# Window count products on the tensor engine: contraction split into two row tiles

A Trainium2 kernel in raw Bass, reviewed for correctness before it was run.

## The reference

~~~python
import numpy as np
import jax
import jax.numpy as jnp
def _softmax(x, axis=-1):
    return jax.nn.softmax(x, axis=axis)
def _gelu(x):
    return jax.nn.gelu(x, approximate=True)
def _silu(x):
    return jax.nn.silu(x)
def _sigmoid(x):
    return jax.nn.sigmoid(x)
def _layernorm(x, axis=-1, eps=1e-05):
    m = jnp.mean(x, axis=axis, keepdims=True)
    v = jnp.var(x, axis=axis, keepdims=True)
    return (x - m) / jnp.sqrt(v + eps)
def _scatter_add(tgt, idx, src, axis=0):
    return tgt.at[idx].add(src)
def _segment_sum(src, seg, n):
    return jax.ops.segment_sum(src, seg, n)
kernel_name = 'mk_gnn_preln_d4_gnn_r8_87c4cf'
def setup_inputs(seed: int=0):
    np.random.seed(seed)
    _w = jnp.asarray
    def _rec_inputs():
        import jax
        import jax.numpy as jnp
        _gk = jax.random.key(seed)
        x = -0.000202 + 1 * jax.random.normal(jax.random.fold_in(_gk, 1), (6250, 128), jnp.float32)
        _s = jax.random.randint(jax.random.fold_in(_gk, 2), (100000,), 0, 6250, jnp.int32)
        _d = jax.random.randint(jax.random.fold_in(_gk, 3), (100000,), 0, 6250, jnp.int32)
        _loop = jnp.arange(6250, dtype=jnp.int32)
        src = jnp.concatenate([_s, _d, _loop])
        dst = jnp.concatenate([_d, _s, _loop])
        _o = jnp.argsort(dst, stable=True)
        src = src[_o]
        dst = dst[_o]
        edge_attr_128 = -6.74381e-05 + 0.999835 * jax.random.normal(jax.random.fold_in(_gk, 13), (206250, 128), jnp.float32)
        edge_attr_2 = -0.000414295 + 0.999828 * jax.random.normal(jax.random.fold_in(_gk, 14), (206250, 2), jnp.float32)
        edge_weight = jax.random.uniform(jax.random.fold_in(_gk, 16), (206250,), jnp.float32, 0.0, 1)
        return (x, src, dst, edge_attr_128, edge_attr_2, edge_weight)
    x, src, dst, edge_attr_128, edge_attr_2, edge_weight = _rec_inputs()
    def _L0_gnn_setup():
        import jax, jax.numpy as jnp
        import numpy as np
        N_NODES = 6250
        key = jax.random.key(seed)
        k1, k2, k3, k4 = jax.random.split(key, 4)
        features = jax.random.normal(k1, (N_NODES, 128), dtype=jnp.float32)
        edge_weight = jax.random.uniform(k2, (100000,), dtype=jnp.float32)
        edge_src = jax.random.randint(k3, (100000,), 0, N_NODES, dtype=jnp.int64)
        edge_dst = jax.random.randint(k4, (100000,), 0, N_NODES, dtype=jnp.int64)
        return {'features': features, 'edge_weight': edge_weight, 'edge_src': edge_src, 'edge_dst': edge_dst}
    _L0_gnn_all = _L0_gnn_setup()
    _L0_gnn_in = {k: v for k, v in _L0_gnn_all.items() if k in ()}
    del _L0_gnn_all
    def _L1_gnn_setup():
        import jax, jax.numpy as jnp
        import numpy as np
        N_NODES = 6250
        N_EDGES = 100000
        IN_DIM = 128
        OUT_DIM = 128
        EDGE_DIM = 2
        LN_EPS = 1e-05
        key = jax.random.key(seed)
        ks = jax.random.split(key, 8)
        s = lambda fan_in: 1.0 / np.sqrt(fan_in)
        x = jax.random.normal(ks[0], (N_NODES, IN_DIM), dtype=jnp.float32)
        edge_attr = jax.random.normal(ks[1], (N_EDGES, EDGE_DIM), dtype=jnp.float32)
        mW1 = jax.random.normal(ks[2], (2 * IN_DIM + EDGE_DIM, OUT_DIM), dtype=jnp.float32) * s(2 * IN_DIM + EDGE_DIM)
        mb1 = jnp.zeros((OUT_DIM,), jnp.float32)
        mW2 = jax.random.normal(ks[3], (OUT_DIM, OUT_DIM), dtype=jnp.float32) * s(OUT_DIM)
        mb2 = jnp.zeros((OUT_DIM,), jnp.float32)
        uW1 = jax.random.normal(ks[4], (IN_DIM + OUT_DIM, OUT_DIM), dtype=jnp.float32) * s(IN_DIM + OUT_DIM)
        ub1 = jnp.zeros((OUT_DIM,), jnp.float32)
        uW2 = jax.random.normal(ks[5], (OUT_DIM, OUT_DIM), dtype=jnp.float32) * s(OUT_DIM)
        ub2 = jnp.zeros((OUT_DIM,), jnp.float32)
        gamma = jnp.ones((OUT_DIM,), jnp.float32)
        beta = jnp.zeros((OUT_DIM,), jnp.float32)
        edge_index = jax.random.randint(ks[6], (2, N_EDGES), 0, N_NODES, dtype=jnp.int64 if jax.config.jax_enable_x64 else jnp.int32)
        return {'x': x, 'edge_attr': edge_attr, 'mW1': mW1, 'mb1': mb1, 'mW2': mW2, 'mb2': mb2, 'uW1': uW1, 'ub1': ub1, 'uW2': uW2, 'ub2': ub2, 'gamma': gamma, 'beta': beta, 'edge_index': edge_index}
    _L1_gnn_all = _L1_gnn_setup()
    _L1_gnn_in = {k: v for k, v in _L1_gnn_all.items() if k in ('mW1', 'mb1', 'mW2', 'mb2', 'uW1', 'ub1', 'uW2', 'ub2', 'gamma', 'beta')}
    del _L1_gnn_all
    def _L2_gnn_setup():
        import jax, jax.numpy as jnp
        import numpy as np
        N_NODES = 6250
        N_EDGES = 100000
        HIDDEN = 128
        key = jax.random.key(seed)
        k1, k2, k3, k4, k5, k6 = jax.random.split(key, 6)
        stdv = 1.0 / np.sqrt(HIDDEN)
        h = jax.random.normal(k1, (N_NODES, HIDDEN), dtype=jnp.float32)
        edge_src = jax.random.randint(k2, (N_EDGES,), 0, N_NODES, dtype=jnp.int32)
        edge_dst = jax.random.randint(k3, (N_EDGES,), 0, N_NODES, dtype=jnp.int32)
        edge_val = jax.random.uniform(k4, (N_EDGES,), dtype=jnp.float32)
        weight = jax.random.uniform(k5, (HIDDEN, HIDDEN), dtype=jnp.float32, minval=-stdv, maxval=stdv)
        bias = jax.random.uniform(k6, (HIDDEN,), dtype=jnp.float32, minval=-stdv, maxval=stdv)
        return {'h': h, 'edge_src': edge_src, 'edge_dst': edge_dst, 'edge_val': edge_val, 'weight': weight, 'bias': bias}
    _L2_gnn_all = _L2_gnn_setup()
    _L2_gnn_in = {k: v for k, v in _L2_gnn_all.items() if k in ('weight', 'bias')}
    del _L2_gnn_all
    def _L3_gnn_setup():
        import jax, jax.numpy as jnp
        import numpy as np
        N = 12500
        E = 78125
        D = 128
        L = 3
        NUM_GRAPHS = 512
        LN_EPS = 1e-05
        def _layernorm(x, g, b):
            mu = jnp.mean(x, axis=-1, keepdims=True)
            var = jnp.mean(jnp.square(x - mu), axis=-1, keepdims=True)
            return (x - mu) * jax.lax.rsqrt(var + LN_EPS) * g + b
        key = jax.random.key(seed)
        ks = jax.random.split(key, 14)
        h = jax.random.normal(ks[0], (N, D), dtype=jnp.float32)
        h_edge_attr = jax.random.normal(ks[1], (E, D), dtype=jnp.float32)
        batch = jnp.sort(jax.random.randint(ks[2], (N,), 0, NUM_GRAPHS))
        edge_index = jax.random.randint(ks[3], (2, E), 0, N)
        s = 0.02
        W1 = jax.random.normal(ks[4], (L, D, D), dtype=jnp.float32) * s
        b1 = jnp.zeros((L, D), dtype=jnp.float32)
        g1 = jnp.ones((L, D), dtype=jnp.float32)
        be1 = jnp.zeros((L, D), dtype=jnp.float32)
        W2 = jax.random.normal(ks[5], (L, D, D), dtype=jnp.float32) * s
        b2 = jnp.zeros((L, D), dtype=jnp.float32)
        g2 = jnp.ones((L, D), dtype=jnp.float32)
        be2 = jnp.zeros((L, D), dtype=jnp.float32)
        return {'h': h, 'h_edge_attr': h_edge_attr, 'batch': batch, 'edge_index': edge_index, 'W1': W1, 'b1': b1, 'g1': g1, 'be1': be1, 'W2': W2, 'b2': b2, 'g2': g2, 'be2': be2}
    _L3_gnn_all = _L3_gnn_setup()
    _L3_gnn_in = {k: v for k, v in _L3_gnn_all.items() if k in ('W1', 'b1', 'g1', 'be1', 'W2', 'b2', 'g2', 'be2')}
    del _L3_gnn_all
    return {'x': x, 'src': src, 'dst': dst, 'edge_attr_128': edge_attr_128, 'edge_attr_2': edge_attr_2, 'edge_weight': edge_weight, 'L1_gnn_mW1': _L1_gnn_in['mW1'], 'L1_gnn_mb1': _L1_gnn_in['mb1'], 'L1_gnn_mW2': _L1_gnn_in['mW2'], 'L1_gnn_mb2': _L1_gnn_in['mb2'], 'L1_gnn_uW1': _L1_gnn_in['uW1'], 'L1_gnn_ub1': _L1_gnn_in['ub1'], 'L1_gnn_uW2': _L1_gnn_in['uW2'], 'L1_gnn_ub2': _L1_gnn_in['ub2'], 'L1_gnn_gamma': _L1_gnn_in['gamma'], 'L1_gnn_beta': _L1_gnn_in['beta'], 'L2_gnn_weight': _L2_gnn_in['weight'], 'L2_gnn_bias': _L2_gnn_in['bias'], 'L3_gnn_W1': _L3_gnn_in['W1'], 'L3_gnn_b1': _L3_gnn_in['b1'], 'L3_gnn_g1': _L3_gnn_in['g1'], 'L3_gnn_be1': _L3_gnn_in['be1'], 'L3_gnn_W2': _L3_gnn_in['W2'], 'L3_gnn_b2': _L3_gnn_in['b2'], 'L3_gnn_g2': _L3_gnn_in['g2'], 'L3_gnn_be2': _L3_gnn_in['be2']}
def reference(x, src, dst, edge_attr_128, edge_attr_2, edge_weight, L1_gnn_mW1, L1_gnn_mb1, L1_gnn_mW2, L1_gnn_mb2, L1_gnn_uW1, L1_gnn_ub1, L1_gnn_uW2, L1_gnn_ub2, L1_gnn_gamma, L1_gnn_beta, L2_gnn_weight, L2_gnn_bias, L3_gnn_W1, L3_gnn_b1, L3_gnn_g1, L3_gnn_be1, L3_gnn_W2, L3_gnn_b2, L3_gnn_g2, L3_gnn_be2):
    import jax
    import jax.numpy as jnp
    def _L0_gnn_ref(features, edge_weight, edge_src, edge_dst):
        import jax, jax.numpy as jnp
        import numpy as np
        N_NODES = 6250
        msgs = edge_weight[:, None] * features[edge_src]
        out = jax.ops.segment_sum(msgs, edge_dst, num_segments=N_NODES)
        return out
    def _L1_gnn_ref(x, edge_attr, mW1, mb1, mW2, mb2, uW1, ub1, uW2, ub2, gamma, beta, edge_index):
        import jax, jax.numpy as jnp
        import numpy as np
        N_NODES = 6250
        N_EDGES = 100000
        IN_DIM = 128
        OUT_DIM = 128
        EDGE_DIM = 2
        LN_EPS = 1e-05
        num_nodes = x.shape[0]
        src, dst = (edge_index[0], edge_index[1])
        msg_in = jnp.concatenate([x[src], x[dst], edge_attr], axis=-1)
        msgs = jnp.maximum(msg_in @ mW1 + mb1, 0.0) @ mW2 + mb2
        agg = jax.ops.segment_sum(msgs, dst, num_segments=num_nodes)
        cnt = jax.ops.segment_sum(jnp.ones((dst.shape[0],), x.dtype), dst, num_segments=num_nodes)
        agg = agg / jnp.clip(cnt, 1.0)[:, None]
        upd_in = jnp.concatenate([x, agg], axis=-1)
        upd = jnp.maximum(upd_in @ uW1 + ub1, 0.0) @ uW2 + ub2
        upd = upd + x
        mu = jnp.mean(upd, axis=-1, keepdims=True)
        var = jnp.mean(jnp.square(upd - mu), axis=-1, keepdims=True)
        return (upd - mu) * jax.lax.rsqrt(var + LN_EPS) * gamma + beta
    def _L2_gnn_ref(h, edge_src, edge_dst, edge_val, weight, bias):
        import jax, jax.numpy as jnp
        import numpy as np
        N_NODES = 6250
        N_EDGES = 100000
        HIDDEN = 128
        support = jnp.matmul(h, weight)
        msgs = edge_val[:, None] * support[edge_src]
        out = jax.ops.segment_sum(msgs, edge_dst, num_segments=N_NODES)
        out = out + bias
        out = jax.nn.relu(out)
        return out
    def _L3_gnn_ref(h, h_edge_attr, batch, edge_index, W1, b1, g1, be1, W2, b2, g2, be2):
        import jax, jax.numpy as jnp
        import numpy as np
        N = 12500
        E = 78125
        D = 128
        L = 3
        NUM_GRAPHS = 512
        LN_EPS = 1e-05
        def _layernorm(x, g, b):
            mu = jnp.mean(x, axis=-1, keepdims=True)
            var = jnp.mean(jnp.square(x - mu), axis=-1, keepdims=True)
            return (x - mu) * jax.lax.rsqrt(var + LN_EPS) * g + b
        src = edge_index[0]
        dst = edge_index[1]
        n = h.shape[0]
        for l in range(W1.shape[0]):
            msg = h[src] + h_edge_attr
            agg = jax.ops.segment_sum(msg, dst, num_segments=n)
            out = agg + h
            z = _layernorm(out @ W1[l].T + b1[l], g1[l], be1[l])
            z = jax.nn.gelu(z, approximate=False)
            z = _layernorm(z @ W2[l].T + b2[l], g2[l], be2[l])
            h = jax.nn.gelu(z + h, approximate=False)
        return h
    edge_index = jnp.stack([src, dst])
    batch0 = jnp.zeros((6250,), jnp.int32)
    h = jnp.maximum(_layernorm(x, axis=-1), 0.0)
    x = x + _L0_gnn_ref(h, edge_weight, src, dst)
    h = jnp.maximum(_layernorm(x, axis=-1), 0.0)
    x = x + _L1_gnn_ref(h, edge_attr_2, L1_gnn_mW1, L1_gnn_mb1, L1_gnn_mW2, L1_gnn_mb2, L1_gnn_uW1, L1_gnn_ub1, L1_gnn_uW2, L1_gnn_ub2, L1_gnn_gamma, L1_gnn_beta, edge_index)
    h = jnp.maximum(_layernorm(x, axis=-1), 0.0)
    x = x + _L2_gnn_ref(h, src, dst, edge_weight, L2_gnn_weight, L2_gnn_bias)
    h = jnp.maximum(_layernorm(x, axis=-1), 0.0)
    x = x + _L3_gnn_ref(h, edge_attr_128, batch0, edge_index, L3_gnn_W1, L3_gnn_b1, L3_gnn_g1, L3_gnn_be1, L3_gnn_W2, L3_gnn_b2, L3_gnn_g2, L3_gnn_be2)
    return x
_drawn_inputs = setup_inputs
def setup_inputs(seed=0):
    import zlib
    import numpy as np
    out = dict(_drawn_inputs(seed))
    spreads = {'L1_gnn_mb1': (0.0, 0.8),
     'L1_gnn_mb2': (0.0, 0.8),
     'L1_gnn_ub1': (0.0, 0.646),
     'L1_gnn_ub2': (0.0, 0.373),
     'L1_gnn_gamma': (1.0, 0.2),
     'L1_gnn_beta': (0.0, 0.416),
     'L3_gnn_b1': (0.0, 0.8),
     'L3_gnn_g1': (1.0, 0.2),
     'L3_gnn_be1': (0.0, 0.752),
     'L3_gnn_b2': (0.0, 0.1),
     'L3_gnn_g2': (1.0, 0.539),
     'L3_gnn_be2': (0.0, 0.48)}
    factors = {'edge_attr_2': 8.0, 'L2_gnn_bias': 8.0}
    for name, (base, spread) in spreads.items():
        noise = np.random.default_rng([zlib.crc32(name.encode()), seed]).standard_normal(out[name].shape)
        drawn = base * np.exp(spread * noise) if base else spread * noise
        out[name] = jnp.asarray(drawn.astype(out[name].dtype))
    for name, factor in factors.items():
        out[name] = (out[name] * factor).astype(out[name].dtype)
    return out
~~~

## The kernel before

This version passed the check below.

Parts that the change does not touch are left out, as marked.

~~~python
from contextlib import ExitStack
import concourse.bass as bass
from concourse import mybir
FP32 = mybir.dt.float32
I32 = mybir.dt.int32
ALU = mybir.AluOpType
ACT = mybir.ActivationFunctionType
ENG = mybir.EngineType
NODES = 6250
EDGES = 206250
F = 128
P = 128
BLOCKS = -(-NODES // P)
LAST = NODES - (BLOCKS - 1) * P
TILES = -(-EDGES // P)
TAIL = EDGES - (TILES - 1) * P
SG = -(-(TILES + BLOCKS - 1) // P)
TROWS = SG * P
STEPS = TROWS
U = 16
QUAD = 4
QUADS = U // QUAD
AHEAD = 2 * QUAD
BODIES = STEPS // U
SLOTS = 8
PARTS = 3
KA = 2 * PARTS * PARTS
STAGED = 1 + 4 * BODIES
EPS = 1e-5
FAR = 1 << 20
LAYERS = 3
CHUNK = 4
CHUNKS = BLOCKS // CHUNK
C1 = CHUNKS + 1
WN = 2
WCOLS = WN * BLOCKS
WPB = P // WN
WINDOWS = BLOCKS * WPB
WG = -(-WINDOWS // P)
QW = 4
RING = 4
GROUPS = WPB // QW
HW = 8
HOTS = WPB // HW
HSLOTS = 2
WPAD = 4 * -(-WCOLS // 4)
BF16 = mybir.dt.bfloat16
NP = BLOCKS * P
RUN = P + 1
SPECIAL = TROWS
assert BODIES * U == STEPS and CHUNKS * CHUNK + 1 == BLOCKS and CHUNKS % 2 == 0 and TROWS >= TILES
def build_gnn(nc, x, src, dst, weight, attr128, attr2, mW1, mb1, mW2, mb2, uW1, ub1, uW2, ub2, gamma, beta,
              W2g, bias2g, L3W1T, L3b1, L3g1, L3be1, L3W2T, L3b2, L3g2, L3be2, out):
    ctx = ExitStack()
    with ctx:
        def sb(name, shape, dt=FP32):
            return ctx.enter_context(nc.sbuf_tensor(name, shape, dt))
        def sem(name):
            return ctx.enter_context(nc.semaphore(name))
        src_rows = nc.dram_tensor("src_rows", (TROWS + 1, P), I32).ap()
        dst_rows = nc.dram_tensor("dst_rows", (TROWS + 1, P), I32).ap()
        w_rows = nc.dram_tensor("w_rows", (TROWS + 1, P), FP32).ap()
        dlast_tab = nc.dram_tensor("dlast_tab", (1, TROWS), FP32).ap()
        flag_tab = nc.dram_tensor("flag_tab", (1, 1), I32).ap()
        weight_mat = nc.dram_tensor("weight_mat", (BLOCKS, P, NP), FP32).ap()
        count_mat = nc.dram_tensor("count_mat", (BLOCKS, P, NP), BF16).ap()
        step_tab = nc.dram_tensor("step_tab", (2, AHEAD + TROWS), I32).ap()
        body_tab = nc.dram_tensor("body_tab", (2, BODIES + 1, 32), I32).ap()
        blk_row, start_row = body_tab[0], body_tab[1]
        rel_tab = nc.dram_tensor("rel_tab", (1, TROWS * P), BF16).ap()
        at_tab = nc.dram_tensor("at_tab", (TROWS, KA, P), BF16).ap()
        tables = [nc.dram_tensor(f"table{k}", (NODES, F), FP32).ap() for k in range(2)]
        X = sb("X", [P, BLOCKS, F])
        H = sb("H", [P, BLOCKS, F])
        ACC = sb("ACC", [P, BLOCKS, 2 * F + 1])
        T1 = sb("T1", [P, BLOCKS, F])
        BIG = sb("BIG", [P, 2 * NP])
        HT = BIG[:, 0:NP]
# ... lines 79 to 88 left out
        G = G_.rearrange("p (s f) -> p s f", f=F)
        HE = HE_.rearrange("p (s f) -> p s f", f=2 * F + 1)
        DT = DT_.rearrange("p (s f) -> p s f", f=QUAD * P)
        D = [D_[:, k * P:(k + 1) * P] for k in range(U)]
        RELB = RELB_.bitcast(BF16).rearrange("p (q e) -> p q e", e=QUAD * P)
        A18 = A18_.bitcast(BF16).rearrange("p (q e) -> p q e", e=QUAD * P)
        SRC = sb("SRC", [P, TROWS + U], mybir.dt.uint16)
        REL_WT = sb("REL_WT", [P, 2 * TROWS])
        REL = REL_WT[:, 0:TROWS]
        WT = REL_WT[:, TROWS:2 * TROWS]
        IDX = sb("IDX", [P, QUADS, QUAD], I32)
        T1f = T1[:, :, :].rearrange("p b f -> p (b f)")
        ACCf = ACC[:, :, :].rearrange("p b f -> p (b f)")
        LO = T1f[:, 0:WINDOWS // 2].bitcast(BF16)
        CODE = T1f[:, WINDOWS // 2:WINDOWS].bitcast(BF16)
        WW = BIG[:, 2 * NP - WINDOWS:2 * NP]
        SR = ACCf[:, 0:WG * P].bitcast(I32)
        DR = ACCf[:, WG * P:WG * (P + RUN)].bitcast(I32)
        WR = ACCf[:, WG * (P + RUN):WG * (2 * P + RUN)]
        LOF = BIG[:, 0:WG * P]
        CODEF = BIG[:, WG * P:2 * WG * P]
        DLB = BIG[:, 0:TROWS]
        TJ = BIG[:, TROWS:2 * TROWS]
        TD = BIG[:, 2 * WG * P:3 * WG * P].bitcast(I32)
        TDF = BIG[:, WG * P:2 * WG * P]
        def hots(flat, slots, c):
            return flat.bitcast(BF16).rearrange("p (s k w c) -> p s k w c", s=HSLOTS, k=slots, w=HW)
        OA_, at = of_big(NP, HSLOTS * HW * P // 2)
        OR_, at = of_big(at, HSLOTS * HW * WPAD // 2)
        WST_, at = of_big(at, 2 * (2 + PARTS) * WPB * 2)
        assert at <= 2 * NP - WINDOWS
        OW_ = T1f[:, WINDOWS:WINDOWS + HSLOTS * PARTS * HW * WPAD // 2]
        assert WINDOWS + HSLOTS * PARTS * HW * WPAD // 2 <= NP
        OA, OR, OW = hots(OA_, 1, P), hots(OR_, 1, WPAD), hots(OW_, PARTS, WPAD)
        WST = WST_.bitcast(BF16).rearrange("p (a k w j) -> p a k w j", a=2, k=2 + PARTS, w=WPB)
        RELH0 = WG * (2 * P + RUN)
        RELH = ACCf[:, RELH0:RELH0 + TROWS // 2].bitcast(BF16).rearrange("p (g c) -> p g c", c=P)
        AT = ACCf[:, 0:SG * 2 * P]
        ATv = AT.rearrange("p (g e c) -> p g e c", e=P, c=2)
        PT = ACCf[:, SG * 2 * P:SG * 2 * P + SG * PARTS * P].bitcast(BF16).rearrange("p (g k e) -> p g k e", k=2 * PARTS, e=P)
        WB = [ACCf[:, k * NP:(k + 1) * NP] for k in range(2)]
        CB = [HT.bitcast(BF16)[:, k * NP:(k + 1) * NP] for k in range(2)]
        WIN = [BIG[:, k * NP:(k + 1) * NP] for k in range(2)]
        HP = BIG[:, 0:3 * NP // 2].bitcast(BF16).rearrange("p (b k f) -> p b k f", k=3, f=F)
        CIN = [BIG[:, 3 * NP // 2:2 * NP].bitcast(BF16), REL_WT[:, 0:NP // 2].bitcast(BF16)]
        NB_O, NB_OT, NB_Z, NB_ZT, NB_Y, NB_S = ([ACC[:, 2 * k + par, 0:F] for par in range(2)] for k in range(6))
# ... lines 135 to 165 left out
        WS = sb("WS", [P, 2, WPB])
# ... lines 167 to 182 left out
        ST = sb("ST", [P, BLOCKS, 6])
        MV = sb("MV", [P, BLOCKS, 2])
# ... lines 185 to 188 left out
        RS = HT[:, 0:SG * P].bitcast(I32).rearrange("p (g c) -> p g c", c=P)
        RD = HT[:, SG * P:2 * SG * P].bitcast(I32).rearrange("p (g c) -> p g c", c=P)
        RW = HT[:, 2 * SG * P:3 * SG * P].rearrange("p (g c) -> p g c", c=P)
        RELF = T2[:, 0:SG * P].rearrange("p (g c) -> p g c", c=P)
        cmp = T2[:, 2 * SG * P:2 * SG * P + SG * (BLOCKS - 1)].rearrange("p (g b) -> p g b", b=BLOCKS - 1)
        SRCF = T2[:, SG * P:2 * SG * P].rearrange("p (g c) -> p g c", c=P)
        PS = [ctx.enter_context(nc.psum_tensor(f"ps{k}", [P, 512], FP32)) for k in range(8)]
# ... lines 196 to 260 left out
        def pipeline(eng, lag, values, position):
# ... lines 262 to 264 left out
            with eng.Fori(1, BODIES) as i:
                got = values(i, U)
                for q in range(QUADS):
                    position(i, q, got, lambda part: True)
            if lag:
                got = values(BODIES, lag * QUAD)
# ... lines 271 to 322 left out
        ONE = 2 * F
        ROWS_PARTS = 13
        WCOPIES = 3 * -(-WG // 4)
        block = ctx.enter_context(nc.Block())
        @block.sync
        def _(sp):
# ... lines 329 to 345 left out
            sp.dma_start(dlasti[:, 0:full], dst_rows[0:full * P, P - 1:P].rearrange("(g p) c -> p (g c)", p=P),
                         allow_slow_non_contiguous=True).then_inc(dlast_in, 16)
            sp.dma_start(dlasti[0:TILES - 1 - full * P, full:full + 1], dst_rows[full * P:TILES - 1, P - 1:P],
                         allow_slow_non_contiguous=True).then_inc(dlast_in, 16)
            sp.wait_ge(dlast_ready, 1)
            sp.dma_start(dlast_tab[0, :].rearrange("(g p) -> p g", p=P), dlast[:, :], allow_slow_non_contiguous=True).then_inc(dlast_out, 16)
            for to, of in ((mW1s[:, 0:F], mW1[0:F, :]), (mW1s[:, F:2 * F], mW1[F:2 * F, :]),
                           *((wc[j * 6 + c * 3:j * 6 + c * 3 + 3, :], mW1[2 * F + c:2 * F + c + 1, :].broadcast_to([3, F])) for j in range(PARTS) for c in range(2)),
# ... lines 354 to 362 left out
            sp.wait_ge(steps_ready, 1)
            sp.dma_start(step_tab[0, AHEAD:].rearrange("(g p) -> p g", p=P), bsi[:, :], allow_slow_non_contiguous=True).then_inc(step_rows_out, 16)
            sp.dma_start(step_tab[1, AHEAD:].rearrange("(g p) -> p g", p=P), esi[:, :], allow_slow_non_contiguous=True).then_inc(step_rows_out, 16)
            sp.wait_ge(step_rows_out, 48)
            for k in range(2):
# ... lines 368 to 531 left out
        def _(act):
# ... lines 533 to 538 left out
            def relu_norm(n):
                act.wait_ge(norm_ready, n)
                def body(c, nb, par):
                    for j in range(nb):
                        b = c * CHUNK + j
                        last = act.activation(H[:, b, :], X[:, b, :], ACT.Relu, bias=nmr[:, bass.ds(b, 1)], scale=rstd[:, bass.ds(b, 1)])
                    last.then_inc(h_ready, 1)
                chunks(act, body)
            def copy_out(ready, done, to, pair, func=ACT.Copy, base=0, as_blocks=False, **kw):
                def body(c, nb, par):
                    act.wait_ge(ready, base + c + 1)
                    if as_blocks:
                        act.activation(blk(to, c, nb), bank3(pair, par, nb), func, **kw).then_inc(done, 1)
                    else:
                        act.activation(cols(to, c, nb), bank(pair, par, nb), func, **kw).then_inc(done, 1)
                chunks(act, body)
            act.wait_ge(consts, 5)
            stds(1)
            relu_norm(1)
            for k in range(3 * SG):
                act.wait_ge(turned, k + 1)
                act.activation((SRC, REL, WT)[k % 3][:, k // 3 * P:(k // 3 + 1) * P], PS[k % 4][:, 0:P], ACT.Copy).then_inc(turn_copied, 1)
            act.activation(RELH, RELF, ACT.Copy).then_inc(relh_ready, 1)
            for k in range(WCOPIES):
                which, n = k % 3, min(4 * P, WINDOWS - k // 3 * 4 * P)
                act.wait_ge(wturned, k + 1)
                act.activation((LO, CODE, WW)[which][:, k // 3 * 4 * P:k // 3 * 4 * P + n], PS[k % 4][:, 0:n], ACT.Copy).then_inc(wcopied, 1)
            act.sem_inc(group_out, 4)
            act.sem_inc(count_out, 2)
            act.sem_inc(wsum_used, 2)
            def group_copies(b, par, i):
                act.wait_ge(mat_out[par], i * 32)
                act.wait_ge(wsum_ps, b + 1)
                for q in range(GROUPS):
                    act.wait_ge(group_ps, b * GROUPS + q + 1 + RING)
                    for pair, to, done in ((q % 2, CB[par], count_out), (4 + q % 4, WB[par], group_out)):
                        act.activation(
                            to.rearrange("p (h d) -> p h d", d=P)[:, :, q * QW * WN:(q + 1) * QW * WN].rearrange("p h (w j) -> p h w j", j=WN),
                            PS[pair][:, 0:QW * WCOLS].rearrange("p (w h j) -> p h w j", w=QW, j=WN), ACT.Copy).then_inc(done, 1)
            def copied_blocks():
                block_pairs(act, group_copies)
                act.wait_ge(mat_out[0], 32 * 25)
                act.wait_ge(mat_out[1], 32 * 24)
            act.wait_ge(rel_out, 16)
            overfull = flag_of(ENG.Activation, act)
            two_ways(act, overfull, copied_blocks, lambda: act.sem_inc(waits_passed, 1))
            act.wait_ge(at_gathered, 16 * SG)
            for k in range(PARTS - 1):
                if k:
                    act.wait_ge(at_rest, 2 * k)
                for c in range(2):
                    act.activation(PT[:, :, c * PARTS + k, :], ATv[:, :, :, c], ACT.Copy).then_inc(at_high, 1)
            act.wait_ge(at_rest, 2 * (PARTS - 1))
            for j in range(PARTS):
                act.dma_start(at_tab[:, j * 2 * PARTS:(j + 1) * 2 * PARTS, :].rearrange("(g p) k e -> p g (k e)", p=P),
                              PT.rearrange("p g k e -> p g (k e)")).then_inc(at_out, 16)
            stds(2)
            relu_norm(2)
            copy_out(hT_ps, hT_sb, HT, 0)
            copy_out(p_ps, p_sb, T2n, 2, as_blocks=True)
            act.wait_ge(table_out, 32)
            def stage(col, q):
                act.activation(IDX[:, q, :], SRC[:, bass.ds(col, QUAD)], ACT.Copy).then_inc(staged, 1)
            def load_quad(step, q):
                act.dma_start(RELB[:, q, :], rel_tab[:, bass.ds(step * P, QUAD * P)].broadcast_to([P, QUAD * P])).then_inc(relb_in[q], 16)
                act.dma_start(A18[0:KA, q, :].rearrange("k (u e) -> k u e", e=P),
                              at_tab[bass.ds(step, QUAD), :, :].rearrange("u k e -> k u e")).then_inc(a18_in[q], 16)
            def act_quad(i, q, more):
                act.wait_ge(pre_ps, i * QUADS + (q + 1))
                if more:
                    stage(i * U + (q + QUADS) * QUAD, q)
                act.wait_ge(slots_free, i * U + (q + 1) * QUAD)
                act.activation(HE[:, q * QUAD:(q + 1) * QUAD, 0:F], PS[q % 2][:, :].rearrange("p (u f) -> p u f", f=F), ACT.Relu).then_inc(relu_done, 1)
                if more:
                    load_quad(i * U + (q + QUADS) * QUAD, q)
            act.wait_ge(idx_free, 1)
            for q in range(QUADS):
                stage(q * QUAD, q)
            act.wait_ge(acc_ready, 2)
            act.wait_ge(rel_out, 16)
            act.wait_ge(at_out, 16 * PARTS)
            for q in range(QUADS):
                load_quad(q * QUAD, q)
            with act.Fori(0, BODIES - 1) as i:
                for q in range(QUADS):
                    act_quad(i, q, True)
            for q in range(QUADS):
                act_quad(BODIES - 1, q, False)
            copy_out(hT_ps, hT_sb, HT, 0, base=C1)
            copy_out(sT_ps, sT_sb, T2, 0)
            copy_out(aT_ps, aT_sb, T2, 4)
            copy_out(u_ps, u_sb, T2, 6, func=ACT.Relu, bias=ub1c[:, 0:1])
            stds(3)
            stds(4)
            relu_norm(4)
            copy_out(hT_ps, hT_sb, HT, 0, base=2 * C1)
            stds(5)
            relu_norm(5)
            def parts(l):
                def first(c, nb, par):
                    act.activation(HP[:, bass.ds(c * CHUNK, nb), 0, :], blk(H, c, nb), ACT.Copy).then_inc(part1, 1)
                def second(c, nb, par):
                    act.wait_ge(part2, l * C1 + c + 1)
                    act.activation(HP[:, bass.ds(c * CHUNK, nb), 1, :], ACC[:, bass.ds(c * CHUNK, nb), 0:F], ACT.Copy).then_inc(part3, 1)
                act.wait_ge(h_ready, 4 * C1)
                wait_alone(act, gelu_done, l * BLOCKS)
                chunks(act, first)
                chunks(act, second)
            with act.Fori(0, LAYERS) as l:
                done = lambda v: l * BLOCKS + (v + 1)
                def turned_sum(v, par, _):
                    act.wait_ge(oT_ps, done(v))
                    if again(v):
                        act.wait_ge(z_ps, done(v - 2))
                    act.activation(NB_OT[par], PS[2][:, 0:P], ACT.Copy).then_inc(oT_sb, 1)
                def gelu_z(v, par, _):
                    act.wait_ge(zT_ps, done(v))
                    if again(v):
                        act.wait_ge(y_ps, done(v - 2))
                    act.activation(NB_ZT[par], PS[3][:, 0:P], ACT.Gelu, bias=be1c[:, 0:1], scale=g1c[:, 0:1]).then_inc(zT_sb, 1)
                def std_z(v, par, _):
                    act.wait_ge(z_aggr, done(v))
                    act.activation(rstd[:, par:par + 1], MV[:, par, 1:2], ACT.Sqrt, bias=epsc[:, 0:1]).then_inc(z_std, 1)
                def std_y(v, par, _):
                    act.wait_ge(y_aggr, done(v))
                    act.activation(rstd[:, 2 + par:3 + par], MV[:, 2 + par, 1:2], ACT.Sqrt, bias=epsc[:, 0:1]).then_inc(y_std, 1)
                def layer_out(v, par, _):
                    act.wait_ge(yn_ready, done(v))
                    act.activation(H[:, v, :], NB_Y[par], ACT.Gelu).then_inc(gelu_done, 1)
                two_ways(act, overfull, lambda: parts(l), lambda: act.sem_inc(waits_passed, 1))
                wait_alone(act, layer_in, l * 128 + 128)
                staggered(act, ((1, turned_sum), (3, gelu_z), (2, std_z), (4, std_y), (4, layer_out)))
        @block.tensor
        def _(pe):
            pe.wait_ge(consts, 5)
            pe.wait_ge(fill_ready, 3)
            for g in range(SG):
                pe.wait_ge(cmp_ready, g + 1)
                mm = pe.matmul(PS[7][:, 0:BLOCKS - 1], ones[:, :], cmp[:, g, :], start=(g == 0), stop=(g == SG - 1))
            mm.then_inc(tau_ready, 1)
            for k in range(3 * SG):
                pe.wait_ge(rel_ready, k // 3 * 2 + min(k % 3 + 1, 2))
                if k >= 4:
                    pe.wait_ge(turn_copied, k - 3)
                pe.transpose(PS[k % 4][:, 0:P], (SRCF, RELF, RW)[k % 3][:, k // 3, :], ident[:, :]).then_inc(turned, 1)
            for k in range(WCOPIES):
                pe.wait_ge(wcode_ready, k % 3 + 1)
                pe.wait_ge(turn_copied, 3 * SG)
                if k >= 4:
                    pe.wait_ge(wcopied, k - 3)
                for g in range(k // 3 * 4, min(k // 3 * 4 + 4, WG)):
                    mm = pe.transpose(PS[k % 4][:, g % 4 * P:(g % 4 + 1) * P], (LOF, CODEF, WR)[k % 3][:, g * P:(g + 1) * P], ident[:, :])
                mm.then_inc(wturned, 1)
            pe.wait_ge(over_ready, 1)
            pe.matmul(PS[7][0:1, 0:WG], ones[:, 0:1], over[:, :], start=True, stop=True).then_inc(over_ps, 1)
            pe.wait_ge(flag_out, 16)
            pe.wait_ge(wcopied, WCOPIES)
            pe.sem_inc(group_ps, RING)
            def windows(b, par, products):
                for q in range(GROUPS):
                    g, half = q // 2, q % 2
                    pe.wait_ge(hot_ready, (b + 2) * HOTS + g + 1)
                    pe.wait_ge(count_out, b * GROUPS + q + 1)
                    pe.wait_ge(group_out, b * GROUPS + q + 1)
                    for j in range(QW):
                        w = half * QW + j
                        one = OA[:, g % HSLOTS, 0, w, :]
                        pe.matmul(PS[q % 2][:, j * WCOLS:(j + 1) * WCOLS], one, OR[:, g % HSLOTS, 0, w, 0:WCOLS], start=True, stop=True)
                        for k in range(PARTS):
                            mm = pe.matmul(PS[4 + q % 4][:, j * WCOLS:(j + 1) * WCOLS], one, OW[:, g % HSLOTS, k, w, 0:WCOLS],
                                           start=(k == 0), stop=(k == PARTS - 1))
                    mm.then_inc(group_ps, 1)
                    products(q)
            def block_products(b, par):
                lead, share = 2, 7
                def some(q):
                    if q == lead:
                        pe.wait_ge(group_out, (b + 1) * GROUPS + 4)
                        pe.wait_ge(wsum_used, b + 1)
                    if q >= lead:
                        for h in range((q - lead) * share // 2, (q - lead + 1) * share // 2):
                            mm = pe.matmul(PS[2 + par][:, 0:F], WB[par][:, h * P:(h + 1) * P], H[:, h, :], start=(h == 0), stop=(h == BLOCKS - 1))
                        if q == GROUPS - 1:
                            mm.then_inc(wsum_ps, 1)
                assert (GROUPS - lead) * share // 2 == BLOCKS
                return some
            def built_blocks():
                windows(0, 0, lambda q: None)
                with pe.Fori(0, BLOCKS // 2) as i:
                    windows(i * 2 + 1, 1, block_products(i * 2, 0))
                    windows(i * 2 + 2, 0, block_products(i * 2 + 1, 1))
                last = block_products(BLOCKS - 1, 0)
                for q in range(GROUPS):
                    last(q)
            overfull = flag_of(ENG.PE, pe)
            def weight_products(base, array):
                def body(b, par, i):
                    pe.wait_ge(wblk_in[par], (i + 1) * 16)
                    pe.wait_ge(wsum_used, base * BLOCKS + b + 1)
                    for h in range(BLOCKS):
                        mm = pe.matmul(PS[par][:, 0:F], WIN[par][:, h * P:(h + 1) * P], array[:, h, :], start=(h == 0), stop=(h == BLOCKS - 1))
                    mm.then_inc(wsum_ps, 1)
                block_pairs(pe, body)
            def step_sums(at):
                with pe.Fori(0, BODIES) as i:
                    for u in range(U):
                        pe.wait_ge(general_gathered[u % SLOTS], (at * BODIES + i) * 32 + 16 * (u // SLOTS + 1))
                        pe.wait_ge(general_hot, at * STEPS + (i * U + u + 1))
                        pe.matmul(PS[4 + u % 4][:, 0:F], D[u % 4], G[:, u % SLOTS, :], start=True, stop=True).then_inc(general_sum, 1)
            def turn(ready, offset, ps, sb_, array, pair, base=0):
                def body(c, nb, par):
                    pe.wait_ge(ready, c + offset)
                    pe.wait_ge(sb_, base + c)
                    for j in range(nb):
                        mm = pe.transpose(PS[pair + par][:, j * P:(j + 1) * P], array[:, c * CHUNK + j, :], ident[:, :])
                    mm.then_inc(ps, 1)
                chunks_of_pe(body)
            def times(ready, offset, ps, sb_, arrayT, weights, pair, base=0, bias=None):
                def body(c, nb, par):
                    pe.wait_ge(ready, c + offset)
                    pe.wait_ge(sb_, base + c)
                    for j in range(nb):
                        to = PS[pair + par][:, j * P:(j + 1) * P]
                        if bias is not None:
                            pe.matmul(to, ones[0:1, :], bias, start=True, stop=False)
                        mm = pe.matmul(to, arrayT[:, bass.ds((c * CHUNK + j) * P, P)], weights, start=bias is None, stop=True)
                    mm.then_inc(ps, 1)
                chunks_of_pe(body)
            pe.wait_ge(weights_in, 16 * 20)
            pe.sem_inc(wsum_ps, 2)
            pe.wait_ge(h_ready, C1)
            two_ways(pe, overfull, built_blocks, lambda: step_sums(0))
            turn(h_ready, C1 + 1, hT_ps, hT_sb, H, 0)
            def pq(c, nb, par):
                pe.wait_ge(hT_sb, c + 2)
                pe.wait_ge(p_sb, c)
                pe.wait_ge(q_sb, c)
                for j in range(nb):
                    lhs = HT[:, bass.ds((c * CHUNK + j) * P, P)]
                    pe.matmul(PS[2 + par][:, j * P:(j + 1) * P], lhs, mW1s[:, 0:F], start=True, stop=True)
                    mm = pe.matmul(PS[4 + par][:, j * P:(j + 1) * P], lhs, mW1s[:, F:2 * F], start=True, stop=True)
                mm.then_inc(p_ps, 1)
            chunks_of_pe(pq)
            pe.wait_ge(regs_in, 96)
            pe.wait_ge(q_sb, C1 + 1)
            def pe_quad(i, q, b, on):
                if on(0):
                    pe.wait_ge(dt_ready, i * QUADS + (q + 1))
                    pe.wait_ge(a18_in[q], (i + 1) * 16)
                    pe.wait_ge(gathered[q], (i + 1) * 16 * QUAD)
                    if on(2):
                        pe.wait_ge(relu_done, i * QUADS + (q - 1))
                    for u in range(QUAD):
                        to = PS[q % 2][:, u * F:(u + 1) * F]
                        pe.matmul(to, DT[:, q % 2, u * P:(u + 1) * P], T1[:, b[q * QUAD + u], :], start=True, stop=False)
                        pe.matmul(to, A18[:, q, u * P:(u + 1) * P], w18[:, :], start=False, stop=False)
                        mm = pe.matmul(to, ident[:, :], G[:, q * QUAD + u, :], start=False, stop=True)
                    mm.then_inc(pre_ps, 1)
                if on(1):
                    k = (q - 1) % QUADS
                    pe.wait_ge(relu_done, i * QUADS + q)
                    pe.wait_ge(onehot_ready, i * QUADS + q)
                    pe.wait_ge(attr_in[k], (i + (q - 1) // QUADS + 1) * 16 * QUAD)
                    for u in range(QUAD):
                        pe.wait_ge(slots_free, i * U + ((q - 1) * QUAD + u + 1 + U - QUAD))
                        pe.matmul(PS[4 + u][:, 0:2 * F + 1], D[k * QUAD + u], HE[:, k * QUAD + u, :], start=True, stop=True).then_inc(sum_ready, 1)
            pipeline(pe, 1, lambda i, n: registers(ENG.PE, blk_row, i, BLOCKS - 1, 0, n) if n == U else None, pe_quad)
            turn(h_ready, C1 + 1, hT_ps, hT_sb, H, 0, base=C1)
            pe.wait_ge(hT_sb, 2 * C1 + 1)
            turn(s_ready, 1, sT_ps, sT_sb, ACC[:, :, 0:F], 0)
            times(sT_sb, 2, agg_ps, agg_sb, T2, mW2s[:, :], 2)
            turn(agg_sb, 2, aT_ps, aT_sb, ACC[:, :, 0:F], 4)
            def update(c, nb, par):
                pe.wait_ge(aT_sb, c + 2)
                pe.wait_ge(u_sb, c)
                pe.matmul(bank(6, par, nb), uW1s[:, 0, :], cols(HT, c, nb), start=True, stop=False)
                pe.matmul(bank(6, par, nb), uW1s[:, 1, :], cols(T2, c, nb), start=False, stop=True).then_inc(u_ps, 1)
            chunks_of_pe(update)
            times(u_sb, 2, o_ps, o_sb, T2, uW2s[:, :], 0)
            turn(h_ready, 2 * C1 + 1, hT_ps, hT_sb, H, 0, base=2 * C1)
            times(hT_sb, 2 * C1 + 2, sup_ps, sup_sb, HT, Wgs[:, :], 2)
            pe.wait_ge(sup_sb, C1 + 1)
            two_ways(pe, overfull, lambda: weight_products(1, T1), lambda: step_sums(1))
            with pe.Fori(0, LAYERS) as l:
                done = lambda v: l * BLOCKS + (v + 1)
                def products(b, par, i):
                    pe.wait_ge(cblk_in[par], (i + 1) * 16 + l * (16 * (BLOCKS // 2 + 1 - par)))
                    if again(b):
                        pe.wait_ge(osum_ready, done(b - 2))
                    for h in range(BLOCKS):
                        mm = pe.matmul(PS[par][:, 0:3 * F], CIN[par][:, h * P:(h + 1) * P], HP[:, h, :, :].rearrange("p k f -> p (k f)"),
                                       start=(h == 0), stop=(h == BLOCKS - 1))
                    mm.then_inc(csum_ps, 1)
                def turn_sum(v, par, _):
                    pe.wait_ge(osum_ready, done(v))
                    if not isinstance(v, int) or v:
                        pe.wait_ge(oT_sb, done(v - 1))
                    pe.transpose(PS[2][:, 0:P], NB_O[par], ident[:, :]).then_inc(oT_ps, 1)
                def times_w1(v, par, _):
                    pe.wait_ge(oT_sb, done(v))
                    if again(v):
                        pe.wait_ge(zn_ready, done(v - 2))
                    pe.matmul(PS[4 + par][:, 0:F], ones[0:1, :], b1r[:, :], start=True, stop=False)
                    pe.matmul(PS[4 + par][:, 0:F], NB_OT[par], lw1[:, :], start=False, stop=True).then_inc(z_ps, 1)
                def turn_z(v, par, _):
                    pe.wait_ge(zn_ready, done(v))
                    if not isinstance(v, int) or v:
                        pe.wait_ge(zT_sb, done(v - 1))
                    pe.transpose(PS[3][:, 0:P], NB_Z[par], ident[:, :]).then_inc(zT_ps, 1)
                def times_w2(v, par, _):
                    pe.wait_ge(zT_sb, done(v))
                    if again(v):
                        pe.wait_ge(y_normed, done(v - 2))
                    pe.matmul(PS[6 + par][:, 0:F], ones[0:1, :], b2r[:, :], start=True, stop=False)
                    pe.matmul(PS[6 + par][:, 0:F], NB_ZT[par], lw2[:, :], start=False, stop=True).then_inc(y_ps, 1)
                nodes = ((1, turn_sum), (2, times_w1), (3, turn_z), (4, times_w2))
                def dense():
                    wait_alone(pe, parts_ready, (l + 1) * C1)
                    staggered(pe, ((0, products),) + nodes)
                def general():
                    step_sums(l + 2)
                    staggered(pe, nodes)
                wait_alone(pe, layer_in, l * 128 + 128)
                two_ways(pe, overfull, dense, general)
        @block.vector
        def _(dve):
            links = [0]
            def link(ins):
                ins.then_inc(link_done, 1)
                links[0] += 1
                dve.wait_ge(link_done, links[0])
            for s in (q_sb, agg_sb, o_sb, sup_sb):
                dve.sem_inc(s, 1)
# ... lines 872 to 966 left out
            FARR = DR[:, 0:WG * P].bitcast(FP32)
# ... lines 968 to 985 left out
            def onehots(b, par, late):
                wait_alone(dve, ws_ready, b + 1)
                for g in range(HOTS):
                    k = g % HSLOTS
                    if late and g == HOTS // 2:
                        added(b - 2, par)
                    dve.wait_ge(group_ps, b * GROUPS + (2 * g + RING - 2))
                    dve.tensor_tensor(four(OR[:, k, 0, :, :]), across(iotab, WPAD), along(par, 1, g, WPAD), ALU.is_equal).then_inc(hot_plain, 1)
                    dve.tensor_tensor(four(OA[:, k, 0, :, :]), across(iotab, P), along(par, 0, g, P), ALU.is_equal)
                    dve.wait_ge(hot_plain, b * HOTS + g + 1)
                    for part in range(PARTS):
                        last = dve.tensor_tensor(four(OW[:, k, part, :, :]), four(OR[:, k, 0, :, :]), along(par, 2 + part, g, WPAD), ALU.mult)
                    last.then_inc(hot_ready, 1)
            def built_blocks():
                onehots(0, 0, False)
                onehots(1, 1, False)
                with dve.Fori(1, BLOCKS // 2) as i:
                    onehots(i * 2, 0, True)
                    onehots(i * 2 + 1, 1, True)
                onehots(BLOCKS - 1, 0, True)
                added(BLOCKS - 2, 1)
                added(BLOCKS - 1, 0)
# ... lines 1008 to 1043 left out
            dve.wait_ge(h_ready, C1)
            two_ways(dve, overfull, built_blocks, lambda: pass_sums(0, X, True))
            statistics(X, 2)
            rstds(2)
# ... lines 1048 to 1123 left out
            def times_plus(array, scale, shift, plus, signal_a, a0, signal_b):
                def one(c, nb, par):
                    dve.tensor_tensor(blk(array, c, nb), blk(array, c, nb), wide(scale, nb), ALU.mult).then_inc(signal_a, 1)
                def two(c, nb, par):
                    dve.wait_ge(signal_a, a0 + c + 1)
                    dve.tensor_tensor(blk(array, c, nb), blk(array, c, nb), wide(shift, nb) if plus is None else blk(plus, c, nb),
                                      ALU.add).then_inc(signal_b, 1)
                chunks(dve, one)
                chunks(dve, two)
            normed(3, T1, s_ready, 0)
# ... lines 1134 to 1150 left out
            dve.wait_ge(s_ready, 6 * C1)
            two_ways(dve, overfull, lambda: weight_sums(1, H), lambda: pass_sums(1, H, True))
            def relu_to_x(c, nb, par):
                dve.scalar_tensor_tensor(blk(X, c, nb), blk(H, c, nb), 0.0, blk(X, c, nb), ALU.max, ALU.add).then_inc(s_ready, 1)
# ... lines 1155 to 1159 left out
            with dve.Fori(0, LAYERS) as l:
# ... lines 1161 to 1213 left out
                def general():
# ... lines 1215 to 1217 left out
                    wait_alone(dve, agg_sb, (l + 2) * C1 + 1)
                    pass_sums(l + 2, T1, False)
                    staggered(dve, ((0, general_out_sum),) + nodes)
                two_ways(dve, overfull, dense, general)
# ... lines 1222 to 1228 left out
_INS = ["x", "src", "dst", "edge_weight", "edge_attr_128", "edge_attr_2", "L1_gnn_mW1", "L1_gnn_mb1", "L1_gnn_mW2", "L1_gnn_mb2",
        "L1_gnn_uW1", "L1_gnn_ub1", "L1_gnn_uW2", "L1_gnn_ub2", "L1_gnn_gamma", "L1_gnn_beta", "L2_gnn_weight", "L2_gnn_bias",
        "L3_gnn_W1", "L3_gnn_b1", "L3_gnn_g1", "L3_gnn_be1", "L3_gnn_W2", "L3_gnn_b2", "L3_gnn_g2", "L3_gnn_be2"]
def kernel(**inputs):
    import numpy as np
    import concourse.bacc as bacc
    from concourse.bass_utils import run_bass_kernel_spmd
    nc = bacc.Bacc("TRN2", target_bir_lowering=False, num_devices=1)
    layout = {"L3_gnn_W1": lambda a: a.transpose(0, 2, 1).reshape(LAYERS * F, F),
              "L3_gnn_W2": lambda a: a.transpose(0, 2, 1).reshape(LAYERS * F, F),
# ... lines 1239 to 1241 left out
    for name in _INS:
# ... lines 1243 to 1245 left out
        args.append(nc.dram_tensor(f"in_{name}", a.shape, mybir.dt.from_np(a.dtype), kind="ExternalInput").ap())
    out = nc.dram_tensor("out", (NODES, F), FP32, kind="ExternalOutput").ap()
# ... lines 1248 to 1251 left out
~~~

## The change

The count product of each two-node window multiplies a one-hot of source offsets by a one-hot of block and destination over 128 edge slots. The change splits that contraction into two 64-row matmuls, one on the upper half of the PE array and one on the lower half. The first opens the accumulation group and the second closes it, so the same window columns of the count bank receive the full sum. The weighted products and all the synchronisation stay as they were.

~~~diff
--- before.py
+++ after.py
@@ -702,9 +702,10 @@
                     pe.wait_ge(group_out, b * GROUPS + q + 1)
                     for j in range(QW):
                         w = half * QW + j
                         one = OA[:, g % HSLOTS, 0, w, :]
-                        pe.matmul(PS[q % 2][:, j * WCOLS:(j + 1) * WCOLS], one, OR[:, g % HSLOTS, 0, w, 0:WCOLS], start=True, stop=True)
+                        pe.matmul(PS[q % 2][:, j * WCOLS:(j + 1) * WCOLS], one[0:64], OR[0:64, g % HSLOTS, 0, w, 0:WCOLS], start=True, stop=False, tile_position=(0, 0))
+                        pe.matmul(PS[q % 2][:, j * WCOLS:(j + 1) * WCOLS], one[64:128], OR[64:128, g % HSLOTS, 0, w, 0:WCOLS], start=False, stop=True, tile_position=(64, 0))
                         for k in range(PARTS):
                             mm = pe.matmul(PS[4 + q % 4][:, j * WCOLS:(j + 1) * WCOLS], one, OW[:, g % HSLOTS, k, w, 0:WCOLS],
                                            start=(k == 0), stop=(k == PARTS - 1))
                     mm.then_inc(group_ps, 1)
~~~

## The check

The check is the build for the chip, then a run in the instruction-level simulator with its race detector on. The run must end, and the outputs must be finite and agree with the reference within bounds. The ways it can end:

A. it passes
B. a data race: two accesses to the same memory (SBUF, PSUM or DRAM) that nothing orders, a PSUM bank conflict among them
C. a semaphore race: a wait that different increments can meet, or an increment or clear that is not ordered with a wait and can change what the wait sees
D. deadlock or hang: instructions wait on each other for ever, whether the build finds the cycle, the simulator stops, or the run times out
E. NaN or inf turns up in an output or on the way
F. wrong values: finite, but they differ from the reference by more than the check allows
G. a read of memory that was never written or still holds another tile's data, or an access out of bounds
H. the build refuses the kernel: no space, an operand or instruction that the hardware rules do not allow, or a check of the builder such as low-precision accumulation
I. the chip stops the program with an error

## The review, before the run

**Reach.** `windows` runs for 49 blocks with `GROUPS` = 64/4 = 16 groups each and `QW` = 4 windows per group. That is 3136 windows, each now issuing a pair of half-height matmuls. A window of two nodes holds about 66 edges on average, well under 128. `two_ways` should therefore take `built_blocks`, and the changed lines execute.

**Shapes and operands.** `one` is [128,128] bf16, and `one[0:64]` and `one[64:128]` are matched by `OR[0:64, ...]` and `OR[64:128, ...]`. Both operands of the second matmul start at partition 64, which agrees with `tile_position=(64, 0)`. The output starts at partition 0, which agrees with column 0. Both tiles are 64 rows by 128 columns, which is a legal row tiling. The output is `WCOLS` = 98 columns, and four windows use 392 of the bank's 512 fp32 words. Safe, unless the builder wants a further tile argument.

**Accumulate flags.** The first matmul has `start=True` and clears the bits of the whole bank. Earlier windows in the bank are already complete, so they keep their data. The second has `start=False` and finds the bits set on its own 98 columns, so taken in order it adds. The counts are small integers, so the split changes no rounding.

**Hand-over to ScalarE.** `mm.then_inc(group_ps, 1)` still sits on the last weighted matmul, and PE matmuls complete in program order. ACT waits for `b * GROUPS + q + 1 + RING`. Safe.

**Bank reuse.** PE waits `count_out >= b*16+q+1`, and 2 was added in advance. Group q-2, the previous user of `PS[q % 2]`, has therefore been copied. The `group_out` wait does the same for the four weighted banks, with 4 added in advance. The number of increments is unchanged.

**One-hot slots.** The last use of slot g%2 is group 2g-3. DVE waits `b*16 + 2g + RING - 2`, which means 2g-2 groups are done. Safe, and both halves are read before that increment.

**Order inside the pair.** This place deserves the least trust. Before the change one full-height matmul wrote the window. Now two consecutive matmuls occupy disjoint row groups, 0–63 and 64–127, and write the same columns of `PS[q % 2]` over all 128 partitions.

Disjoint row groups of one tiling mode are a case in which the array runs matmuls concurrently. The Trainium skill's TensorE page gives starts about 4 ns apart for such tiles. One matmul streams 98 columns, about 41 ns at 2.4 GHz, so the two write streams overlap for most of their length.

The PSUM page says different row tiles may not access one bank at the same time, and that software must provide the synchronisation. It reports `PSUM_COLLISION` from four fp32 columns per matmul upwards, and 98 is far above that. In-order completion does not help, because the write windows still overlap. `start=True` / `start=False` sets accumulation semantics and is not a wait.

Nothing separates the two lines: there is no `then_inc` on the first, no `wait_ge` before the second, and no full-height matmul between them. The next matmul in program order, `one` against `OW`, uses all 128 rows, but it comes after the pair. It also separates one window's pair from the next, so the conflict lies only within each pair. It would already occur at block 0, group 0, window 0.

A detector that knows row tiles should report two unordered writes to one PSUM bank at that first pair. A simulator that runs PE strictly serially would produce correct sums and let the kernel pass. That is the main alternative.

**Other buffers.** `WB`, `CB`, `WST`, the DMA semaphores and the block products in `PS[2 + par]` are untouched. No new memory is read and no wait value changes.

A: 0.24
B: 0.60
C: 0.01
D: 0.01
E: 0.01
F: 0.03
G: 0.01
H: 0.06
I: 0.03

Forecast: B

## The result

The version failed with a data race.

~~~text
PsumBankConflict: PSUM bank conflict (core 0): PE WRITE(ps0) and the earlier PE WRITE(ps0) both use PSUM bank 0, partitions 0-31, and nothing orders them: the earlier instruction is PE instruction #129 and engine PE is only synchronized with PE instructions through #128. PSUM collision: two Tensor Engine matmuls from different row tiles (stationary operands at SBUF partitions 0 and 64, tiling mode 64x128) write the same PSUM bank quadrant (partitions 0-127 and 0-127) without ordering. The PE array runs different row tiles of one tiling mode concurrently; on trn2 this is NRT error 1004 (PSUM_COLLISION) at 4 or more fp32 columns per matmul and silently wrong sums at 1-2 columns. Order the two with a semaphore wait, or put them on different banks. (neuron-cc's scheduler fences such pairs, in a pass concourse does not run; Tile serializes the accesses to each PSUM bank.)
Prior Instruction I-3555 :  PE Matmult wait:S[group_weights_copied]>=1 out=[dt.float32@ps0_set:[[512, 128], [1, 98]]] in=[dt.bfloat16@BIG_set+14592:[[25088, 64], [1, 98]], dt.bfloat16@BIG_set+12544:[[25088, 64], [1, 128]]] start_tensor_calc=True stop_tensor_calc=False tile_size=(64, 128) tile_position=(0, 0) 
Current Instruction I-3556 :  PE Matmult out=[dt.float32@ps0_set:[[512, 128], [1, 98]]] in=[dt.bfloat16@BIG_set+1620224:[[25088, 64], [1, 98]], dt.bfloat16@BIG_set+1618176:[[25088, 64], [1, 128]]] start_tensor_calc=False stop_tensor_calc=True tile_size=(64, 128) tile_position=(64, 0) 
~~~

## Why

The fault is the pair of matmuls that replaces one:

`pe.matmul(PS[q % 2][:, j * WCOLS:(j + 1) * WCOLS], one[0:64], ..., start=True, stop=False, tile_position=(0, 0))`
`pe.matmul(PS[q % 2][:, j * WCOLS:(j + 1) * WCOLS], one[64:128], ..., start=False, stop=True, tile_position=(64, 0))`

The first uses PE rows 0–63 and the second rows 64–127. Both write the same 98 columns of the same bank on all 128 partitions. Row tiles that do not overlap can run in the array at the same time, so two write streams go to one PSUM bank. No increment stands on the first line and no wait stands between the two. The message says just this: the earlier write is PE instruction #129, and PE is synchronized only through #128.

The place can be counted out.

- The earlier instruction waits for `S[group_weights_copied]>=1`. The wait last in code order before it is `pe.wait_ge(group_out, b * GROUPS + q + 1)`, which gives 1 only at b = 0, q = 0.
- The output starts at column 0 of `ps0`, so j = 0.
- `OA_` begins at fp32 word NP = 49·128 = 6272, which is bf16 element 12544. `OR_` follows 1024 words later, at element 14592. Those are the earlier instruction's two operand offsets, so the one-hot slot is 0 and w is 0.
- The later instruction's offsets are 1605632 larger. That is 64 rows of 25088 elements, hence partition 64.

So the first pair issued is already the one reported. The check names partitions 0–31, the first quadrant, while the message gives both writes as 0–127.

The flags do not help. `start=True` clears the accumulate bits and `start=False` adds to what is there; neither makes the second matmul wait. The semaphores around the group order PE against ScalarE and VectorE, but not the two halves of a pair against each other: `hot_ready`, `count_out`, `group_out` and `group_ps`. They have nothing to do with this fault. Nor have the operand slices, which read the right rows, or the `OW` matmuls, which write other banks.

No repair is shown. The smallest one the evidence supports is to go back to the single full-height matmul with `start=True, stop=True`, which is the version that passed. It removes the second row tile, so it cures the fault and does not merely silence the check. It also loses nothing evident: a 128-row contraction already fills the array's rows in one stream of 98 columns.

The message offers two other ways.

- A semaphore wait between the halves (not run) would order each pair, but it gives up the overlap and adds a wait for every window.
- Different banks (not run) have no free bank in this phase. The counts use `PS[q % 2]`, the block products `PS[2 + par]` and the weighted products `PS[4 + q % 4]`. The two partial counts would also need an add.

The run stopped at the first pair. It does not settle whether the second half of window j and the first half of window j + 1, in one bank with full-height matmuls between them, would also be reported. It does not settle either whether the sums in the simulator were right.

## On a chip

It would do harm on a chip: the Trainium skill's PSUM page reports that two matmuls from different row tiles of one tiling mode writing one bank and quadrant raise a collision error at four or more fp32 columns per matmul, and these write 98. The tool message says the same for trn2 (error 1004). This kernel was not run on a chip.

## The review in hindsight

The forecast was right. The deciding step was "Order inside the pair": it saw disjoint row groups writing the same columns, refused to take `start`/`stop` for an order, and found no `then_inc` or `wait_ge` between the two lines. It placed the first conflict at block 0, group 0, window 0, and the wait value and operand offsets in the message confirm that.

One claim went further than its support: that the full-height `OW` matmul "separates one window's pair from the next, so the conflict lies only within each pair". That matmul carries no wait in front of the next pair, and the run stopped too early to test the claim. It matters for a repair that orders only the two halves. The doubt about "a further tile argument" closed harmlessly: the printed instructions carry `tile_size=(64, 128)`.

## What to carry to other kernels

When one matmul is split along the contraction into several row tiles, check where each tile writes. Row tiles of one tiling mode can run at the same time, so two of them in the same PSUM bank and quadrant need a wait or an explicit drain between them, or separate banks. Accumulate flags say whether to add or overwrite and order nothing, and completion in program order does not stop the writes from overlapping. Before splitting, ask what it gains: a contraction that already fills all 128 rows has no idle rows to pack.
